# A change to a kernel

A Trainium2 kernel in Tile for eight cores. Each change is traced through the code before it is run; then its result is given, and at the end why.

## The kernel

This version passes the check below. Lines that stand in the diff are not repeated here, as marked.

~~~python
import numpy as np
import ml_dtypes
import concourse.bass as bass
import concourse.tile as tile
from concourse import mybir
from concourse.libnrt import (
    PhysicalAddress,
    get_dma_mask_from_physical,
    logical_to_physical_core_id,
)
F32 = mybir.dt.float32
BF16 = mybir.dt.bfloat16
F16 = mybir.dt.float16
ACT = mybir.ActivationFunctionType
ALU = mybir.AluOpType
AX = mybir.AxisListType
NCORE = 8
NIMG = 8
T = 198
NTOK = NIMG * T
NT = 13
D = 192
HEADS = 12
M16 = 1536.0
def input_shard_spec():
    return {"x": (("core_a", "core_b", "hbm"), None, None, None)}
def _tables():
    ident = np.eye(128, dtype=np.float32)
    inv = 1.0 / 10000.0 ** (np.arange(0, 16, 2, dtype=np.float32) / 16.0)
    fr = np.arange(T, dtype=np.float32)[:, None] * inv[None, :]
    fr = np.repeat(fr, 2, axis=-1)
    blk = np.concatenate([np.cos(fr).T, np.sin(fr).T], 0)
    cs = np.tile(blk, (4, 2)).astype(np.float32)
    dup = np.zeros((128, 128), np.float32)
    for h in range(4):
        for a in range(32):
# ... lines 37 to 201 stand in the diff
                        dst = xT[:, :, t0:t0 + 196].rearrange("p (c i) (y q) -> p c i q y", i=2, y=14)
# ... lines 203 to 221 stand in the diff
            nc.vector.bn_aggr(mv[:r], st[:r])
            u = sp.tile([128, 1], F32, name="u1")
# ... lines 224 to 270 stand in the diff
                        lhsT=ke[g][b:b + 32, h // 4, n * T + hf * 99:n * T + hf * 99 + 99],
                        rhs=qe[g][b:b + 32, h // 4, n * T:(n + 1) * T],
# ... lines 273 to 381 stand in the diff
                    if r == 0:
                        if p == 0:
                            cc.wait_entry_barrier(synchronizes=[])
                        tot = 0
# ... lines 386 to 437 stand in the diff
~~~

## The check

Each version is built for the chip and then run in the instruction-level simulator with its race detector on. The run must end, and the outputs must be finite and agree with the reference within bounds. A version can fail by a data race, a semaphore race, a deadlock, NaN or inf, wrong values, a read of memory that it has not written, or a refusal by the build. The simulator fills memory that was never written with NaN and refuses most reads of bytes that still belong to an earlier tile. Tile gives a tile its slot at its first write; tiles of one tag take their slots in the order in which the code first writes them, while other ready work may be reordered; a deadlock over slots is found when the kernel is built. The race detector takes semaphore waits and drains, with what follows from them, as order. Queue order serves between TensorE's matmuls and transposes, except in the row-tile case below; on another engine it does not order a compute instruction's write after an earlier compute instruction's read, whatever the distance. It also counts as data races, when nothing orders them, two engines on one PSUM bank and 32-partition quadrant, reads included; two matmuls from different row tiles of one tiling mode into one bank and quadrant; and two Pool instructions in which different Q7 cores both read or both write the same 16 partitions, the cores being counted from each operand's start partition. A wait on an engine's compute instruction covers its earlier compute instructions. Most reads of SBUF or PSUM bytes last written under another tensor's name are refused, padding included.

## Change 1, to the kernel above

~~~diff
--- before.py
+++ after.py
@@ -37,165 +37,175 @@
             for b in range(32):
                 if a % 16 == b % 16:
                     dup[h * 32 + a, h * 32 + b] = 1.0
-    sel = np.zeros((128, NTOK), np.float32)
+    sel = np.zeros((3, NTOK), np.float32)
     for i in range(NIMG):
         sel[0, i * T] = 1.0
         sel[1, i * T + 1] = 1.0
         sel[2, i * T + 2:(i + 1) * T] = 1.0
-    bf = np.concatenate([ident, dup, sel], 1).astype(ml_dtypes.bfloat16)
-    return bf, ident.astype(np.float16), cs
+    bf = np.concatenate([ident, dup], 1).astype(ml_dtypes.bfloat16)
+    return bf, sel.astype(ml_dtypes.bfloat16), ident.astype(np.float16), cs
+def rows(t):
+    return min(128, NTOK - t * 128)
 def kernel(tc, ins, outs):
     nc = tc.nc
     ins = {k: v[tuple(slice(None) for _ in v.shape)] for k, v in ins.items()}
     x = ins["x"]
     out = outs[0][:, :, :].flatten_outer_dims()
-    tb, t16, tcs = _tables()
+    tb, tsel, t16, tcs = _tables()
     tb_d = nc.inline_tensor(tb, name="tab_bf")
+    sel_d = nc.inline_tensor(tsel, name="tab_sel")
     t16_d = nc.inline_tensor(t16, name="tab_f16")
     cs_d = nc.inline_tensor(tcs, name="tab_cs")
+    recv = nc.dram_tensor("recv_rows", [(NCORE - 1) * NTOK, D], BF16)
+    PIECES = [(0, 4), (4, 8), (8, 11), (11, 13)]
     with tc.tile_pool(name="const", bufs=1) as cp, \
-            tc.tile_pool(name="ework", bufs=2) as ewp, \
+            tc.tile_pool(name="patch", bufs=1) as xp, \
+            tc.tile_pool(name="work", bufs=2) as wp, \
+            tc.tile_pool(name="ffn", bufs=3) as fp, \
             tc.tile_pool(name="small", bufs=6) as sp, \
-            tc.tile_pool(name="psum", bufs=8, space=bass.MemoryType.PSUM) as pp:
-        patch_pool = tc.tile_pool(name="patch", bufs=1)
-        xp = patch_pool.__enter__()
-        obuf = cp.tile([128, NT, D], BF16, name="obuf")
-        recv = cp.tile([128, NCORE - 1, NT, D], BF16, name="recv")
-        def bank(shape, dt, name):
-            t = pp.tile([128, 2048 // mybir.dt.size(dt)], dt, tag="bank", name=name)
-            return t
-        xg = []
+            tc.tile_pool(name="psum", bufs=1, space=bass.MemoryType.PSUM) as pp:
+        TAGS = {"s": 3, "pv": 1, "ug": 2, "m": 2}
+        def bank(dt, name, tag):
+            return pp.tile([128, 2048 // mybir.dt.size(dt)], dt, tag=tag, bufs=TAGS[tag], name=name)
         PG = [(0, 3), (3, 6), (6, 8)]
-        for g, (ia, ib) in enumerate(PG):
-            P = (ib - ia) * 42
-            xt_ = xp.tile([P, 16 * 224], BF16, name=f"xg{g}")
-            eng = nc.sync if g % 2 == 0 else nc.scalar
-            eng.dma_start(
-                out=xt_[:],
-                in_=x[ia:ib].rearrange("n c (py pi) w -> (n c py) (pi w)", pi=16),
-            )
-            xg.append(xt_)
-        tabs = cp.tile([128, 256 + NTOK], BF16, name="tabs")
-        nc.gpsimd.dma_start(out=tabs[:], in_=tb_d[:, :])
+        xg = [xp.tile([(b - a) * 42, 16 * 224], BF16, name=f"xg{g}") for g, (a, b) in enumerate(PG)]
+        def load_x(g, eng):
+            ia, ib = PG[g]
+            eng.dma_start(out=xg[g][:], in_=x[ia:ib].rearrange("n c (py pi) w -> (n c py) (pi w)", pi=16))
+        tabs = cp.tile([128, 256], BF16, name="tabs")
+        wl = xp.tile([96, 2, 768], BF16, name="wl")
+        wq = xp.tile([96, 6, D], BF16, name="wq")
+        wpj = xp.tile([96, 2, D], BF16, name="wpj")
+        wi = xp.tile([128, 8, D], BF16, name="wi")
+        wo = xp.tile([96, 2, 512], BF16, name="wo")
+        cs = cp.tile([128, 2 * T], F32, name="cs")
+        id16 = cp.tile([128, 128], F16, name="id16")
+        selw = cp.tile([128, D], BF16, name="selw")
+        sel = cp.tile([128, NTOK], BF16, name="sel")
+        wpT = cp.tile([97, 2, D], BF16, name="wpT")
+        gin_b = cp.tile([128, D], BF16, name="gin_b")
+        gout_b = cp.tile([128, 512], BF16, name="gout_b")
+        nc.vector.memset(selw[:], 0.0)
+        nc.vector.memset(sel[:], 0.0)
+        load_x(0, nc.sync)
+        nc.scalar.dma_start(out=tabs[:], in_=tb_d[:, :])
+        nc.scalar.dma_start(out=wl[:], in_=ins["L0_tok_W_lin"].rearrange("(a p) f -> p a f", p=96))
+        nc.sync.dma_start(out=wq[:], in_=ins["L0_attn_w_qkv"].rearrange("(a p) f -> p a f", p=96))
+        nc.gpsimd.dma_start(out=sel[0:3, :], in_=sel_d[:, :])
+        nc.gpsimd.dma_start(out=selw[0:1, :], in_=ins["cls_tok"].flatten_outer_dims())
+        nc.gpsimd.dma_start(out=selw[1:2, :], in_=ins["L0_tok_cls_token"])
+        nc.gpsimd.dma_start(out=selw[2:3, :], in_=ins["L0_tok_b_lin"].unsqueeze(0))
+        nc.scalar.dma_start(out=cs[:], in_=cs_d[:, :])
+        load_x(1, nc.sync)
+        nc.gpsimd.dma_start(out=wpj[:], in_=ins["L0_attn_w_proj"].rearrange("(a p) f -> p a f", p=96))
+        nc.gpsimd.dma_start(out=wpT[96:97, 1, :], in_=ins["L0_attn_b_proj"].unsqueeze(0))
+        nc.gpsimd.dma_start(out=wi[:], in_=ins["L0_ffn_w_in"].rearrange("(a p) f -> p a f", p=128))
+        nc.gpsimd.dma_start(out=wo[:], in_=ins["L0_ffn_w_out"].rearrange("(a p) f -> p a f", p=96))
+        load_x(2, nc.sync)
+        nc.sync.dma_start(out=id16[:], in_=t16_d[:, :])
+        nc.sync.dma_start(out=gin_b[:], in_=ins["L0_ffn_g_in"].unsqueeze(0).broadcast_to((128, D)))
+        nc.sync.dma_start(out=gout_b[:], in_=ins["L0_ffn_g_out"].unsqueeze(0).broadcast_to((128, 512)))
         ident = tabs[:, 0:128]
         dupm = tabs[:, 128:256]
-        sel = tabs[:, 256:256 + NTOK]
-        wl = xp.tile([96, 2, 768], BF16, name="wl")
-        nc.sync.dma_start(out=wl[:], in_=ins["L0_tok_W_lin"].rearrange("(a p) f -> p a f", p=96))
-        wq = xp.tile([96, 6, D], BF16, name="wq")
-        nc.scalar.dma_start(out=wq[:], in_=ins["L0_attn_w_qkv"].rearrange("(a p) f -> p a f", p=96))
-        cs = cp.tile([128, 2 * T], F32, name="cs")
-        nc.gpsimd.dma_start(out=cs[:], in_=cs_d[:, :])
-        id16 = cp.tile([128, 128], F16, name="id16")
-        nc.gpsimd.dma_start(out=id16[:], in_=t16_d[:, :])
-        selw = cp.tile([128, D], BF16, name="selw")
-        nc.vector.memset(selw[:], 0.0)
-        nc.sync.dma_start(out=selw[0:1, :], in_=ins["cls_tok"].flatten_outer_dims())
-        nc.sync.dma_start(out=selw[1:2, :], in_=ins["L0_tok_cls_token"])
-        nc.sync.dma_start(out=selw[2:3, :], in_=ins["L0_tok_b_lin"].unsqueeze(0))
-        wpj = xp.tile([96, 2, D], BF16, name="wpj")
-        nc.scalar.dma_start(out=wpj[:], in_=ins["L0_attn_w_proj"].rearrange("(a p) f -> p a f", p=96))
-        wi = xp.tile([128, 8, D], BF16, name="wi")
-        nc.gpsimd.dma_start(out=wi[:], in_=ins["L0_ffn_w_in"].rearrange("(a p) f -> p a f", p=128))
-        wo = xp.tile([96, 2, 512], BF16, name="wo")
-        nc.gpsimd.dma_start(out=wo[:], in_=ins["L0_ffn_w_out"].rearrange("(a p) f -> p a f", p=96))
-        gin_b = cp.tile([128, D], BF16, name="gin_b")
-        nc.gpsimd.dma_start(out=gin_b[:], in_=ins["L0_ffn_g_in"].unsqueeze(0).broadcast_to((128, D)))
-        gout_b = cp.tile([128, 512], BF16, name="gout_b")
-        nc.gpsimd.dma_start(out=gout_b[:], in_=ins["L0_ffn_g_out"].unsqueeze(0).broadcast_to((128, 512)))
         ex = cp.tile([128, 4], F32, name="ex")
         nc.vector.memset(ex[:, 0:1], 0.5)
         nc.vector.memset(ex[:, 1:2], -0.5)
         nc.vector.memset(ex[:, 2:3], -4.0)
         ones_f = cp.tile([128, 128], F32, name="ones_f")
         nc.vector.memset(ones_f[:], 1.0)
+        obuf = cp.tile([128, NT, D], BF16, name="obuf")
         xT = cp.tile([128, 6, NTOK], BF16, name="xT")
         for i in range(NIMG):
-            nc.gpsimd.memset(xT[:, :, i * T:i * T + 2], 0.0)
+            nc.vector.memset(xT[:, :, i * T:i * T + 2], 0.0)
         zT = cp.tile([96, 2, NTOK], BF16, name="zT")
         h_all = cp.tile([128, NT, D], F32, name="h_all")
         attnT = cp.tile([97, 2, NTOK], BF16, name="attnT")
-        nc.gpsimd.memset(attnT[96:97, 1, :], 1.0)
+        va = [cp.tile([99, 2, HEADS, 17], BF16, name=f"va{s}") for s in range(3)]
         wlT = cp.tile([128, 6, D], BF16, name="wlT")
-        for hf in range(2):
-            ps = bank(None, BF16, "ps_wl")
-            for j in range(3):
-                for a in range(2):
-                    o = (j * 2 + a) * 96
-                    nc.tensor.transpose(ps[:, o:o + 96], wl[:, a, (hf * 3 + j) * 128:(hf * 3 + j + 1) * 128], ident[:96, :96])
-            nc.vector.tensor_copy(wlT[:, hf * 3:hf * 3 + 3, :], ps[:, 0:576].rearrange("p (j f) -> p j f", j=3))
         wqk = cp.tile([96, 2, 768], BF16, name="wqk")
         wv = cp.tile([96, 2, D], BF16, name="wv")
-        for kc in range(2):
-            ps = bank(None, BF16, "ps_wq")
-            for a in range(6):
-                nc.tensor.transpose(ps[:96, a * 96:(a + 1) * 96], wq[:, a, kc * 96:(kc + 1) * 96], ident[:96, :96])
-            src = ps[:96, 0:384].rearrange("p (h d) -> p h d", d=16)
-            srcp = ps[:96, 0:384].rearrange("p (h i two) -> p h i two", i=8, two=2)
-            dst = wqk[:, kc, :].rearrange("p (h e) -> p h e", e=32)
-            dstp = wqk[:, kc, :].rearrange("p (h e i two) -> p h e i two", e=2, i=8, two=2)
-            nc.vector.tensor_copy(dst[:, :, 0:16], src)
-            nc.vector.tensor_scalar(out=dstp[:, :, 1, :, 0], in0=srcp[:, :, :, 1], scalar1=-1.0, scalar2=None, op0=ALU.mult)
-            nc.vector.tensor_copy(dstp[:, :, 1, :, 1], srcp[:, :, :, 0])
-            nc.vector.tensor_copy(wv[:, kc, :], ps[:96, 384:576])
-        wpT = cp.tile([97, 2, D], BF16, name="wpT")
-        nc.sync.dma_start(out=wpT[96:97, 1, :], in_=ins["L0_attn_b_proj"].unsqueeze(0))
-        ps = bank(None, BF16, "ps_wp")
-        for kc in range(2):
-            for a in range(2):
-                o = kc * D + a * 96
-                nc.tensor.transpose(ps[:96, o:o + 96], wpj[:, a, kc * 96:(kc + 1) * 96], ident[:96, :96])
-        nc.vector.tensor_copy(wpT[:96, :, :], ps[:96, 0:2 * D].rearrange("p (k f) -> p k f", k=2))
-        def ternary(w, P, nfree, total, name):
-            red = cp.tile([P, 1], F32, name=name + "red")
-            nc.vector.tensor_reduce(out=red[:], in_=w, axis=AX.XY, op=ALU.add, apply_absolute_value=True)
-            sm = bank(None, F32, name + "sm")
-            nc.tensor.matmul(sm[:, 0:1], lhsT=ones_f[:P, :], rhs=red[:], start=True, stop=True)
-            sd = cp.tile([128, 1], F32, name=name + "sd")
-            nc.vector.tensor_scalar(out=sd[:], in0=sm[:, 0:1], scalar1=1.0 / total, scalar2=1e-5, op0=ALU.mult, op1=ALU.max)
-            sc = cp.tile([128, 1], F32, name=name + "sc")
-            nc.vector.reciprocal(sc[:], sd[:])
-            q = xp.tile([P] + nfree, F32, name=name + "q")
-            nc.gpsimd.tensor_scalar(out=q[:], in0=w, scalar1=sc[:P], scalar2=1.0, op0=ALU.mult, op1=ALU.min)
-            q16 = xp.tile([P] + nfree, F16, name=name + "q16")
-            nc.gpsimd.tensor_scalar(out=q16[:], in0=q[:], scalar1=-1.0, scalar2=M16, op0=ALU.max, op1=ALU.add)
-            return q16, sd
-        qi, sd_i = ternary(wi[:], 128, [8, D], 1024 * D, "wi_")
-        qo, sd_o = ternary(wo[:], 96, [2, 512], 512 * D, "wo_")
         winT = cp.tile([96, 2, 1024], BF16, name="winT")
-        for kc in range(2):
-            ps = bank(None, F16, "ps_wi")
-            for a in range(8):
-                nc.tensor.transpose(ps[:96, a * 128:(a + 1) * 128], qi[:, a, kc * 96:(kc + 1) * 96], id16[:])
-            nc.vector.tensor_scalar(out=winT[:, kc, :], in0=ps[:96, :], scalar1=-M16, scalar2=None, op0=ALU.add)
         woutT = cp.tile([128, 4, D], BF16, name="woutT")
-        ps = bank(None, F16, "ps_wo")
-        for j in range(4):
-            for a in range(2):
-                o = j * D + a * 96
-                nc.tensor.transpose(ps[:, o:o + 96], qo[:, a, j * 128:(j + 1) * 128], id16[:96, :96])
-        nc.vector.tensor_scalar(out=woutT[:], in0=ps[:, 0:768].rearrange("p (j f) -> p j f", j=4), scalar1=-M16, scalar2=None, op0=ALU.add)
-        wsc_i = cp.tile([128, 1], F32, name="wsc_i")
-        nc.vector.tensor_scalar(out=wsc_i[:], in0=sd_i[:], scalar1=1e-5, scalar2=None, op0=ALU.mult)
-        wsc_o = cp.tile([128, 1], F32, name="wsc_o")
-        nc.vector.tensor_scalar(out=wsc_o[:], in0=sd_o[:], scalar1=1e-5, scalar2=None, op0=ALU.mult)
-        def rows(t):
-            return min(128, NTOK - t * 128)
+        wsc = {}
+        def prep_wlin():
+            for hf in range(2):
+                ps = bank(BF16, "ps_wl", "s")
+                for j in range(3):
+                    for a in range(2):
+                        o = (j * 2 + a) * 96
+                        nc.tensor.transpose(ps[:, o:o + 96], wl[:, a, (hf * 3 + j) * 128:(hf * 3 + j + 1) * 128], ident[:96, :96])
+                nc.scalar.copy(wlT[:, hf * 3:hf * 3 + 3, :], ps[:, 0:576].rearrange("p (j f) -> p j f", j=3))
+        def prep_wqkv():
+            for kc in range(2):
+                ps = bank(BF16, "ps_wq", "ug")
+                for a in range(6):
+                    nc.tensor.transpose(ps[:96, a * 96:(a + 1) * 96], wq[:, a, kc * 96:(kc + 1) * 96], ident[:96, :96])
+                src = ps[:96, 0:384].rearrange("p (h d) -> p h d", d=16)
+                srcp = ps[:96, 0:384].rearrange("p (h i two) -> p h i two", i=8, two=2)
+                dst = wqk[:, kc, :].rearrange("p (h e) -> p h e", e=32)
+                dstp = wqk[:, kc, :].rearrange("p (h e i two) -> p h e i two", e=2, i=8, two=2)
+                nc.vector.tensor_copy(dst[:, :, 0:16], src)
+                nc.vector.tensor_scalar(out=dstp[:, :, 1, :, 0], in0=srcp[:, :, :, 1], scalar1=-1.0, scalar2=None, op0=ALU.mult)
+                nc.scalar.copy(dstp[:, :, 1, :, 1], srcp[:, :, :, 0])
+                nc.scalar.copy(wv[:, kc, :], ps[:96, 384:576])
+        def prep_ffn():
+            ps = bank(BF16, "ps_wp", "m")
+            for kc in range(2):
+                for a in range(2):
+                    o = kc * D + a * 96
+                    nc.tensor.transpose(ps[:96, o:o + 96], wpj[:, a, kc * 96:(kc + 1) * 96], ident[:96, :96])
+            nc.scalar.copy(wpT[:96, :, :], ps[:96, 0:2 * D].rearrange("p (k f) -> p k f", k=2))
+            yield
+            q16s = {}
+            for name, w, P, nfree, total in (("i", wi, 128, [8, D], 1024 * D), ("o", wo, 96, [2, 512], 512 * D)):
+                red = cp.tile([P, 1], F32, name="red" + name)
+                junk = xp.tile([P] + nfree, BF16, name="junk" + name)
+                nc.scalar.activation(junk[:], w[:], ACT.Abs, accum_out=red[:])
+                sm = bank(F32, "sm", "m")
+                nc.tensor.matmul(sm[:, 0:1], lhsT=ones_f[:P, :], rhs=red[:], start=True, stop=True)
+                sd = cp.tile([128, 1], F32, name="sd" + name)
+                nc.vector.tensor_scalar(out=sd[:], in0=sm[:, 0:1], scalar1=1.0 / total, scalar2=1e-5, op0=ALU.mult, op1=ALU.max)
+                sc = cp.tile([128, 1], F32, name="sc" + name)
+                nc.vector.reciprocal(sc[:], sd[:])
+                ws = cp.tile([128, 1], F32, name="ws" + name)
+                nc.vector.tensor_scalar(out=ws[:], in0=sd[:], scalar1=1e-5, scalar2=None, op0=ALU.mult)
+                wsc[name] = ws
+                q16 = xp.tile([P] + nfree, F16, name="q16" + name)
+                nc.gpsimd.tensor_scalar(out=q16[:], in0=w[:], scalar1=sc[:P], scalar2=M16, op0=ALU.mult, op1=ALU.add)
+                nc.vector.tensor_scalar(out=q16[:], in0=q16[:], scalar1=M16 - 1.0, scalar2=M16 + 1.0, op0=ALU.max, op1=ALU.min)
+                q16s[name] = q16
+                yield
+            qi, qo = q16s["i"], q16s["o"]
+            for kc in range(2):
+                ps = bank(F16, "ps_wi", "m")
+                for a in range(8):
+                    nc.tensor.transpose(ps[:96, a * 128:(a + 1) * 128], qi[:, a, kc * 96:(kc + 1) * 96], id16[:])
+                nc.vector.tensor_scalar(out=winT[:, kc, :], in0=ps[:96, :], scalar1=-M16, scalar2=None, op0=ALU.add)
+                yield
+            ps = bank(F16, "ps_wo", "m")
+            for j in range(4):
+                for a in range(2):
+                    o = j * D + a * 96
+                    nc.tensor.transpose(ps[:, o:o + 96], qo[:, a, j * 128:(j + 1) * 128], id16[:96, :96])
+            nc.vector.tensor_scalar(out=woutT[:], in0=ps[:, 0:768].rearrange("p (j f) -> p j f", j=4), scalar1=-M16, scalar2=None, op0=ALU.add)
+            yield
         flip = [0]
         def patch_group(g):
             ia, ib = PG[g]
             ni = ib - ia
             P = ni * 42
-            xr = xp.tile([P, 2, 14, 128], BF16, name=f"xr{g}")
             for ih in range(2):
-                nc.vector.tensor_copy(
-                    xr[:, ih].rearrange("p px (pi pj) -> p pi px pj", pj=16),
+                xr = xp.tile([P, 14, 128], BF16, name="xr", tag="xr", bufs=3)
+                eng = nc.gpsimd if (g > 0 and ih == 1) else nc.vector
+                eng.tensor_copy(
+                    xr[:].rearrange("p px (pi pj) -> p pi px pj", pj=16),
                     xg[g][:, ih * 1792:(ih + 1) * 1792].rearrange("p (pi px pj) -> p pi px pj", pi=8, px=14),
                 )
+                yield
                 for ph in range(2):
-                    ps = bank(None, BF16, "ps_x")
+                    ps = bank(BF16, "ps_x", "ug")
                     for k in range(7):
-                        nc.tensor.transpose(ps[:, k * P:(k + 1) * P], xr[:, ih, ph * 7 + k, :], ident[:P, :P])
+                        nc.tensor.transpose(ps[:, k * P:(k + 1) * P], xr[:, ph * 7 + k, :], ident[:P, :P])
                     pv = ps[:, 0:7 * P].rearrange("p (k n c y) -> p k n c y", k=7, n=ni, c=3)
                     for n in range(ni):
                         t0 = (ia + n) * T + 2
@@ -203,19 +213,21 @@
                         d = dst[:, :, ih, ph * 7:ph * 7 + 7, :]
                         s = pv[:, :, n, :, :].rearrange("p k c y -> p c k y")
                         flip[0] ^= 1
-                        if flip[0]:
+                        if flip[0] or g > 0:
+                            nc.scalar.copy(d, s)
+                        else:
                             nc.vector.tensor_copy(d, s)
-                        else:
-                            nc.scalar.copy(d, s)
+                    yield
         def embed_tile(t):
             r = rows(t)
             t0 = t * 128
-            ps = bank(None, F32, "ps_e")
+            ps = bank(F32, "ps_e", "m")
             nc.tensor.matmul(ps[:r, :D], lhsT=sel[:, t0:t0 + r], rhs=selw[:], start=True, stop=False)
             for j in range(6):
                 nc.tensor.matmul(ps[:r, :D], lhsT=xT[:, j, t0:t0 + r], rhs=wlT[:, j, :], start=False, stop=(j == 5))
             h = h_all[:r, t, :]
             nc.scalar.copy(h, ps[:r, :D])
+            yield
             st = sp.tile([128, 6], F32, name="st1")
             nc.vector.bn_stats(st[:r], h)
             mv = sp.tile([128, 2], F32, name="mv1")
@@ -224,47 +236,56 @@
             nc.gpsimd.tensor_scalar(out=u[:r], in0=mv[:r, 1:2], scalar1=1.0, scalar2=1e-5, op0=ALU.mult, op1=ALU.add)
             rs = sp.tile([128, 1], F32, name="rs1")
             nc.gpsimd.tensor_tensor(out=rs[:r], in0=u[:r], in1=ex[:r, 1:2], op=ALU.pow)
-            z = ewp.tile([128, D], BF16, name="z")
+            yield
+            z = fp.tile([128, D], BF16, name="z")
             nc.vector.tensor_scalar(out=z[:r], in0=h, scalar1=mv[:r, 0:1], scalar2=rs[:r], op0=ALU.subtract, op1=ALU.mult)
-            pt = bank(None, BF16, "ps_zt")
+            yield
+            pt = bank(BF16, "ps_zt", "m")
             for kc in range(2):
                 nc.tensor.transpose(pt[:96, kc * 128:kc * 128 + r], z[:r, kc * 96:(kc + 1) * 96], ident[:r, :r])
             nc.vector.tensor_copy(zT[:, :, t0:t0 + r], pt[:96, 0:256].rearrange("p (k q) -> p k q", k=2)[:, :, :r])
-        qe, ke, va = {}, {}, {}
-        for s in range(4):
-            v_ = cp.tile([99, 2, HEADS, 17], BF16, name=f"va{s}")
-            nc.gpsimd.memset(v_[:], 1.0)
-            va[s] = v_
+            yield
+        qe, ke = {}, {}
         def qkv_group(g):
             c0 = g * 2 * T
             N = 2 * T
             q_t = wp.tile([128, 3, N], BF16, name="q_t")
-            k_t = wp.tile([128, 3, N], BF16, name="k_t")
+            k_t = wp.tile([128, 3, N], BF16, name="k_t", bufs=1)
             kd = wp.tile([128, 3, N], BF16, name="kd")
-            for j in range(6):
-                ps = bank(None, F32, "ps_qk")
+            qe[g], ke[g] = q_t, kd
+            for j in (3, 0, 4, 1, 5, 2):
+                ps = bank(F32, "ps_qk", "m")
                 for kc in range(2):
                     nc.tensor.matmul(ps[:, :N], lhsT=wqk[:, kc, j * 128:(j + 1) * 128], rhs=zT[:, kc, c0:c0 + N], start=(kc == 0), stop=(kc == 1))
                 dst = q_t[:, j, :] if j < 3 else k_t[:, j - 3, :]
                 nc.vector.tensor_tensor(out=dst, in0=ps[:, :N], in1=cs[:], op=ALU.mult)
-            for j in range(3):
-                ps = bank(None, F32, "ps_kd")
-                nc.tensor.matmul(ps[:, :N], lhsT=dupm, rhs=k_t[:, j, :], start=True, stop=True)
-                nc.scalar.copy(kd[:, j, :], ps[:, :N])
-            qe[g], ke[g] = q_t, kd
+                yield
+                if j < 3:
+                    ps = bank(F32, "ps_kd", "m")
+                    nc.tensor.matmul(ps[:, :N], lhsT=dupm, rhs=k_t[:, j, :], start=True, stop=True)
+                    nc.scalar.copy(kd[:, j, :], ps[:, :N])
+                    yield
         def attn_image(i):
             g, n = i // 2, i % 2
-            v_ = va[i % 4]
-            ps = bank(None, F32, "ps_v")
+            v_ = va[i % 3]
+            ps = bank(F32, "ps_v", "m")
             for hf in range(2):
                 c0 = i * T + hf * 99
                 for kc in range(2):
                     nc.tensor.matmul(ps[:99, hf * D:(hf + 1) * D], lhsT=zT[:, kc, c0:c0 + 99], rhs=wv[:, kc, :], start=(kc == 0), stop=(kc == 1))
             nc.scalar.copy(v_[:, :, :, 0:16], ps[:99, 0:2 * D].rearrange("p (a h d) -> p a h d", a=2, d=16))
             PT = wp.tile([99, HEADS, 2, T], BF16, name="PT")
+            pv = [None]
+            def pv_head(h):
+                if pv[0] is None:
+                    pv[0] = bank(F32, "ps_pv", "pv")
+                for qt in range(2):
+                    o = qt * 204 + h * 17
+                    for hf in range(2):
+                        nc.tensor.matmul(pv[0][:, o:o + 17], lhsT=PT[:, h, hf, qt * 70:qt * 70 + 128], rhs=v_[:, hf, h, :], start=(hf == 0), stop=(hf == 1))
             for h in range(HEADS):
                 b = 32 * (h % 4)
-                s_ps = bank(None, F32, "ps_s")
+                s_ps = bank(F32, "ps_s", "s")
                 for hf in range(2):
                     nc.tensor.matmul(
                         s_ps[:99, hf * T:(hf + 1) * T],
@@ -273,109 +294,130 @@
                         start=True, stop=True,
                     )
                 nc.scalar.activation(PT[:, h, :, :], s_ps[:99, 0:2 * T].rearrange("p (a q) -> p a q", a=2), ACT.Exp, scale=0.25)
-            pv = bank(None, F32, "ps_pv")
-            for qt in range(2):
-                for h in range(HEADS):
-                    o = qt * 204 + h * 17
-                    for hf in range(2):
-                        nc.tensor.matmul(pv[:, o:o + 17], lhsT=PT[:, h, hf, qt * 70:qt * 70 + 128], rhs=v_[:, hf, h, :], start=(hf == 0), stop=(hf == 1))
-            pvv = pv[:, 0:408].rearrange("p (h e) -> p h e", e=17)
+                if h >= 4:
+                    pv_head(h - 4)
+                yield
+            for h in range(HEADS - 4, HEADS):
+                pv_head(h)
+            yield
+            pvv = pv[0][:, 0:408].rearrange("p (h e) -> p h e", e=17)
             R = wp.tile([128, 24, 1], F32, name="R")
             nc.vector.reciprocal(R[:], pvv[:, :, 16:17])
             at = wp.tile([128, 2, D], BF16, name="at")
             nc.vector.tensor_tensor(out=at[:].rearrange("p a (h d) -> p (a h) d", d=16), in0=pvv[:, :, 0:16], in1=R[:].broadcast_to((128, 24, 16)), op=ALU.mult)
-            pt = bank(None, BF16, "ps_at")
+            yield
+            pt = bank(BF16, "ps_at", "m")
             for kc in range(2):
                 for qt in range(2):
                     o = (kc * 2 + qt) * 128
                     nc.tensor.transpose(pt[:96, o:o + 128], at[:, qt, kc * 96:(kc + 1) * 96], ident[:])
             ptv = pt[:96, 0:512].rearrange("p (k a q) -> p k a q", k=2, a=2)
             nc.vector.tensor_copy(attnT[:96, :, i * T:i * T + 99], ptv[:, :, 0, 0:99])
-            nc.scalar.copy(attnT[:96, :, i * T + 99:(i + 1) * T], ptv[:, :, 1, 29:128])
+            nc.vector.tensor_copy(attnT[:96, :, i * T + 99:(i + 1) * T], ptv[:, :, 1, 29:128])
+            yield
         def ffn_tile(t):
             r = rows(t)
             t0 = t * 128
-            ps = bank(None, F32, "ps_pj")
+            wsc_i, wsc_o = wsc["i"], wsc["o"]
+            ps = bank(F32, "ps_pj", "m")
             nc.tensor.matmul(ps[:r, :D], lhsT=attnT[:96, 0, t0:t0 + r], rhs=wpT[:96, 0, :], start=True, stop=False)
             nc.tensor.matmul(ps[:r, :D], lhsT=attnT[:97, 1, t0:t0 + r], rhs=wpT[:97, 1, :], start=False, stop=True)
-            h1 = wp.tile([128, D], F32, name="h1", bufs=3)
+            h1 = fp.tile([128, D], F32, name="h1")
             nc.vector.tensor_tensor(out=h1[:r], in0=ps[:r, :D], in1=h_all[:r, t, :], op=ALU.add)
+            yield
             st = sp.tile([128, 6], F32, name="st2")
             nc.vector.bn_stats(st[:r], h1[:r])
             mv = sp.tile([128, 2], F32, name="mv2")
             nc.vector.bn_aggr(mv[:r], st[:r])
-            hc = wp.tile([128, D], F32, name="hc")
-            nc.vector.scalar_tensor_tensor(out=hc[:r], in0=h1[:r], scalar=mv[:r, 0:1], in1=gin_b[:r], op0=ALU.subtract, op1=ALU.mult)
-            A = sp.tile([128, 1], F32, name="A1")
-            nc.vector.tensor_reduce(out=A[:r], in_=hc[:r], axis=AX.X, op=ALU.max, apply_absolute_value=True)
             u = sp.tile([128, 1], F32, name="u2")
             nc.gpsimd.tensor_scalar(out=u[:r], in0=mv[:r, 1:2], scalar1=1e-10 * (1 + 1e-6), scalar2=1e-21, op0=ALU.mult, op1=ALU.add)
             tcc = sp.tile([128, 2], F32, name="tcc")
             nc.gpsimd.tensor_tensor(out=tcc[:r], in0=u[:r].broadcast_to((r, 2)), in1=ex[:r, 0:2], op=ALU.pow)
+            hc = fp.tile([128, D], F32, name="hc")
+            nc.vector.scalar_tensor_tensor(out=hc[:r], in0=h1[:r], scalar=mv[:r, 0:1], in1=gin_b[:r], op0=ALU.subtract, op1=ALU.mult)
+            A = sp.tile([128, 1], F32, name="A1")
+            nc.vector.tensor_reduce(out=A[:r], in_=hc[:r], axis=AX.X, op=ALU.max, apply_absolute_value=True)
+            yield
             Bs = sp.tile([128, 1], F32, name="Bs")
             nc.vector.tensor_scalar(out=Bs[:r], in0=A[:r], scalar1=tcc[:r, 0:1], scalar2=1.0 / 127.0, op0=ALU.max, op1=ALU.mult)
             rB = sp.tile([128, 1], F32, name="rB")
             nc.vector.reciprocal(rB[:r], Bs[:r])
+            q1 = fp.tile([128, D], F16, name="q1")
+            nc.vector.tensor_scalar(out=q1[:r], in0=hc[:r], scalar1=rB[:r], scalar2=M16, op0=ALU.mult, op1=ALU.add)
             bet = sp.tile([128, 1], F32, name="bet")
             nc.vector.tensor_scalar(out=bet[:r], in0=Bs[:r], scalar1=tcc[:r, 1:2], scalar2=wsc_i[:r], op0=ALU.mult, op1=ALU.mult)
             hb = sp.tile([128, 1], F32, name="hb")
             nc.vector.tensor_scalar(out=hb[:r], in0=bet[:r], scalar1=0.5, scalar2=None, op0=ALU.mult)
-            q1 = wp.tile([128, D], F16, name="q1")
-            nc.vector.tensor_scalar(out=q1[:r], in0=hc[:r], scalar1=rB[:r], scalar2=M16, op0=ALU.mult, op1=ALU.add)
-            pt = bank(None, F16, "ps_q1")
-            for kc in range(2):
-                nc.tensor.transpose(pt[:96, kc * 128:kc * 128 + r], q1[:r, kc * 96:(kc + 1) * 96], id16[:r, :r])
-            q1T = wp.tile([96, 2, 128], BF16, name="q1T")
-            nc.vector.tensor_scalar(out=q1T[:, :, :r], in0=pt[:96, 0:256].rearrange("p (k q) -> p k q", k=2)[:, :, :r], scalar1=-M16, scalar2=None, op0=ALU.add)
-            up = bank(None, F32, "ps_up")
-            gt = bank(None, F32, "ps_gt")
-            for kc in range(2):
-                nc.tensor.matmul(gt[:r, :], lhsT=q1T[:, kc, :r], rhs=winT[:, kc, 512:1024], start=(kc == 0), stop=(kc == 1))
-            for kc in range(2):
-                nc.tensor.matmul(up[:r, :], lhsT=q1T[:, kc, :r], rhs=winT[:, kc, 0:512], start=(kc == 0), stop=(kc == 1))
-            th = wp.tile([128, 512], F32, name="th")
-            nc.scalar.activation(th[:r], gt[:r, :], ACT.Tanh, scale=hb[:r])
-            y1 = wp.tile([128, 512], F32, name="y1")
-            nc.vector.scalar_tensor_tensor(out=y1[:r], in0=th[:r], scalar=1.0, in1=gt[:r, :], op0=ALU.add, op1=ALU.mult)
-            y2 = wp.tile([128, 512], F32, name="y2")
-            nc.vector.tensor_tensor(out=y2[:r], in0=y1[:r], in1=up[:r, :], op=ALU.mult)
-            sq = wp.tile([128, 512], BF16, name="sq")
-            SS = sp.tile([128, 1], F32, name="SS")
-            nc.scalar.activation(sq[:r], y2[:r], ACT.Square, accum_out=SS[:r])
-            y3 = wp.tile([128, 512], F32, name="y3")
-            nc.gpsimd.tensor_tensor(out=y3[:r], in0=y2[:r], in1=gout_b[:r], op=ALU.mult)
-            A2 = sp.tile([128, 1], F32, name="A2")
-            nc.vector.tensor_reduce(out=A2[:r], in_=y3[:r], axis=AX.X, op=ALU.max, apply_absolute_value=True)
             b4 = sp.tile([128, 1], F32, name="b4")
             nc.gpsimd.tensor_tensor(out=b4[:r], in0=bet[:r], in1=ex[:r, 2:3], op=ALU.pow)
             w2 = sp.tile([128, 1], F32, name="w2")
             nc.gpsimd.tensor_scalar(out=w2[:r], in0=b4[:r], scalar1=4e-16, scalar2=1e30, op0=ALU.mult, op1=ALU.min)
+            yield
+            pt = bank(F16, "ps_q1", "m")
+            for kc in range(2):
+                nc.tensor.transpose(pt[:96, kc * 128:kc * 128 + r], q1[:r, kc * 96:(kc + 1) * 96], id16[:r, :r])
+            q1T = fp.tile([96, 2, 128], BF16, name="q1T")
+            nc.vector.tensor_scalar(out=q1T[:, :, :r], in0=pt[:96, 0:256].rearrange("p (k q) -> p k q", k=2)[:, :, :r], scalar1=-M16, scalar2=None, op0=ALU.add)
+            yield
+            gt = bank(F32, "ps_gt", "ug")
+            up = bank(F32, "ps_up", "ug")
+            for kc in range(2):
+                nc.tensor.matmul(gt[:r, :], lhsT=q1T[:, kc, :r], rhs=winT[:, kc, 512:1024], start=(kc == 0), stop=(kc == 1))
+            for kc in range(2):
+                nc.tensor.matmul(up[:r, :], lhsT=q1T[:, kc, :r], rhs=winT[:, kc, 0:512], start=(kc == 0), stop=(kc == 1))
+            th = fp.tile([128, 512], F32, name="th")
+            nc.scalar.activation(th[:r], gt[:r, :], ACT.Tanh, scale=hb[:r])
+            yield
+            y1 = fp.tile([128, 512], F32, name="y1")
+            nc.vector.scalar_tensor_tensor(out=y1[:r], in0=th[:r], scalar=1.0, in1=gt[:r, :], op0=ALU.add, op1=ALU.mult)
+            y2 = fp.tile([128, 512], F32, name="y2")
+            nc.vector.tensor_tensor(out=y2[:r], in0=y1[:r], in1=up[:r, :], op=ALU.mult)
+            yield
+            sq = fp.tile([128, 512], BF16, name="sq")
+            SS = sp.tile([128, 1], F32, name="SS")
+            nc.scalar.activation(sq[:r], y2[:r], ACT.Square, accum_out=SS[:r])
+            y3 = fp.tile([128, 512], F32, name="y3")
+            nc.gpsimd.tensor_tensor(out=y3[:r], in0=y2[:r], in1=gout_b[:r], op=ALU.mult)
+            yield
             u2 = sp.tile([128, 1], F32, name="u3")
             nc.vector.tensor_scalar(out=u2[:r], in0=SS[:r], scalar1=1e-10 / 512.0, scalar2=w2[:r], op0=ALU.mult, op1=ALU.add)
             tc2 = sp.tile([128, 2], F32, name="tc2")
             nc.gpsimd.tensor_tensor(out=tc2[:r], in0=u2[:r].broadcast_to((r, 2)), in1=ex[:r, 0:2], op=ALU.pow)
+            A2 = sp.tile([128, 1], F32, name="A2")
+            nc.vector.tensor_reduce(out=A2[:r], in_=y3[:r], axis=AX.X, op=ALU.max, apply_absolute_value=True)
+            yield
             Bs2 = sp.tile([128, 1], F32, name="Bs2")
             nc.vector.tensor_scalar(out=Bs2[:r], in0=A2[:r], scalar1=tc2[:r, 0:1], scalar2=1.0 / 127.0, op0=ALU.max, op1=ALU.mult)
             rB2 = sp.tile([128, 1], F32, name="rB2")
             nc.vector.reciprocal(rB2[:r], Bs2[:r])
             gam = sp.tile([128, 1], F32, name="gam")
             nc.vector.tensor_scalar(out=gam[:r], in0=Bs2[:r], scalar1=tc2[:r, 1:2], scalar2=wsc_o[:r], op0=ALU.mult, op1=ALU.mult)
-            q2 = wp.tile([128, 512], F16, name="q2")
+            q2 = fp.tile([128, 512], F16, name="q2")
             nc.gpsimd.tensor_scalar(out=q2[:r], in0=y3[:r], scalar1=rB2[:r], scalar2=M16, op0=ALU.mult, op1=ALU.add)
-            pt2 = bank(None, F16, "ps_q2")
+            yield
+            pt2 = bank(F16, "ps_q2", "m")
             for j in range(4):
                 nc.tensor.transpose(pt2[:, j * 128:j * 128 + r], q2[:r, j * 128:(j + 1) * 128], id16[:r, :r])
-            q2T = wp.tile([128, 4, 128], BF16, name="q2T")
+            q2T = fp.tile([128, 4, 128], BF16, name="q2T")
             nc.scalar.activation(q2T[:, :, :r], pt2[:, 0:512].rearrange("p (j q) -> p j q", j=4)[:, :, :r], ACT.Copy, bias=-M16)
-            po = bank(None, F32, "ps_o")
+            yield
+            po = bank(F32, "ps_o", "m")
             for j in range(4):
                 nc.tensor.matmul(po[:r, :D], lhsT=q2T[:, j, :r], rhs=woutT[:, j, :], start=(j == 0), stop=(j == 3))
             nc.vector.scalar_tensor_tensor(out=obuf[:r, t, :], in0=po[:r, :D], scalar=gam[:r], in1=h1[:r], op0=ALU.mult, op1=ALU.add)
-        pieces = [(0, 4), (4, 8), (8, 11), (11, 13)]
-        nc.gpsimd.memset(recv[:].rearrange("p a t f -> p (a t f)").bitcast(F32), 0.0)
-        with tc.collective(replica_groups=[list(range(8))], shared_outs=[recv[:]], sems=len(pieces)) as cc:
+            yield
+        recv_v = recv[:, :]
+        def rrows(s, a, b):
+            if b == NT:
+                return None
+            return recv_v[s * NTOK + a * 128:s * NTOK + b * 128, :].rearrange("(t p) f -> p t f", p=128)
+        def splits(a, b):
+            if b == NT:
+                return ([(a, 12)] if a < 12 else []) + [(12, 13)]
+            return [(a, b)]
+        with tc.collective(replica_groups=[list(range(8))], shared_outs=[recv_v], sems=len(PIECES)) as cc:
             def send(p):
-                a, b = pieces[p]
+                a, b = PIECES[p]
                 for arm in tc.SwitchCoreId([mybir.EngineType.Pool]):
                     r = arm.logical % 8
                     root = logical_to_physical_core_id(arm.logical - r, arm.node_id_4)
@@ -386,52 +428,113 @@
                         for s in range(1, 8):
                             src = logical_to_physical_core_id(arm.logical + s, arm.node_id_4)
                             tot += get_dma_mask_from_physical(src, root).bit_count()
-                        cc.wait_inc(cc.sems[p], tot, acquire=[recv[:, :, a:b, :]])
+                        tot *= len(splits(a, b))
+                        cc.wait_inc(cc.sems[p], tot, acquire=[recv_v])
                     else:
                         pa = PhysicalAddress.from_phys(root)
-                        cc.remote_dma(
-                            recv[:, r - 1, a:b, :], obuf[:, a:b, :],
-                            remote_sem=cc.sems[p], pid=pa.pnc, routing_id=pa.rid,
-                            dma_engine_mask=get_dma_mask_from_physical(arm.pa.phys, root),
+                        base = (r - 1) * NTOK
+                        for (ta, tb_) in splits(a, b):
+                            if ta == 12:
+                                k = rows(12)
+                                dst = recv_v[base + 1536:base + 1536 + k, :]
+                                src_ap = obuf[:k, 12, :]
+                            else:
+                                dst = recv_v[base + ta * 128:base + tb_ * 128, :].rearrange("(t p) f -> p t f", p=128)
+                                src_ap = obuf[:, ta:tb_, :]
+                            cc.remote_dma(
+                                dst, src_ap,
+                                remote_sem=cc.sems[p], pid=pa.pnc, routing_id=pa.rid,
+                                dma_engine_mask=get_dma_mask_from_physical(arm.pa.phys, root),
+                            )
+            def store_piece(p):
+                a, b = PIECES[p]
+                e = min(b * 128, NTOK)
+                for arm in tc.SwitchCoreId([mybir.EngineType.SP]):
+                    if arm.logical % 8 == 0:
+                        nc.sync.dma_start(
+                            out=out[NTOK:, :].rearrange("(s t) f -> s t f", t=NTOK)[:, a * 128:e, :],
+                            in_=recv_v.rearrange("(s t) f -> s t f", t=NTOK)[:, a * 128:e, :],
                         )
-            def store_recv(p):
-                a, b = pieces[p]
-                for s in range(NCORE):
-                    src = obuf if s == 0 else None
-                    row0 = s * NTOK
-                    eng = nc.sync
-                    bf = min(b, 12)
-                    view = obuf[:, a:bf, :] if s == 0 else recv[:, s - 1, a:bf, :]
-                    eng.dma_start(out=out[row0 + a * 128:row0 + bf * 128, :].rearrange("(t p) f -> p t f", p=128), in_=view)
-                    if b == NT:
-                        r = rows(12)
-                        view = obuf[:r, 12, :] if s == 0 else recv[:r, s - 1, 12, :]
-                        eng.dma_start(out=out[row0 + 12 * 128:row0 + 12 * 128 + r, :], in_=view)
-            nc.gpsimd.memset(obuf[:, 12, :], 0.0)
-            emb_done = 0
-            ffn_done = 0
-            sent = 0
-            for g in range(3):
-                patch_group(g)
-                lim = PG[g][1] * T
-                while emb_done < NT and (emb_done * 128 + rows(emb_done)) <= lim:
-                    embed_tile(emb_done)
-                    emb_done += 1
-            patch_pool.__exit__(None, None, None)
-            work_pool = tc.tile_pool(name="work", bufs=2, reuse_waits="tile")
-            wp = work_pool.__enter__()
-            for g in range(4):
-                qkv_group(g)
-                for n in range(2):
-                    i = 2 * g + n
-                    attn_image(i)
-                    lim = (i + 1) * T
-                    while ffn_done < NT and ffn_done * 128 + rows(ffn_done) <= lim:
-                        ffn_tile(ffn_done)
-                        ffn_done += 1
-                        if ffn_done == pieces[sent][1]:
-                            send(sent)
-                            sent += 1
-            for p in range(len(pieces)):
-                store_recv(p)
-            work_pool.__exit__(None, None, None)
+                for (ta, tb_) in splits(a, b):
+                    if ta == 12:
+                        nc.scalar.dma_start(out=out[1536:NTOK, :], in_=obuf[:rows(12), 12, :])
+                    else:
+                        nc.scalar.dma_start(out=out[ta * 128:tb_ * 128, :].rearrange("(t p) f -> p t f", p=128), in_=obuf[:, ta:tb_, :])
+            def run(gen):
+                for _ in gen:
+                    pass
+            prep_wlin()
+            run(patch_group(0))
+            prep_wqkv()
+            def interleave(*gens):
+                gens = list(gens)
+                while gens:
+                    for g_ in list(gens):
+                        try:
+                            next(g_)
+                        except StopIteration:
+                            gens.remove(g_)
+            interleave(*[embed_tile(t) for t in range(4)])
+            nc.gpsimd.memset(attnT[96:97, 1, :], 1.0)
+            for v_ in va:
+                nc.gpsimd.memset(v_[:], 1.0)
+            run(qkv_group(0))
+            qkv_ready = {0}
+            def prep_thread():
+                yield from prep_ffn()
+                yield from patch_group(1)
+                for t in range(4, 9):
+                    yield from embed_tile(t)
+                yield from qkv_group(1)
+                qkv_ready.add(1)
+                yield from patch_group(2)
+                for t in range(9, 13):
+                    yield from embed_tile(t)
+                yield from qkv_group(2)
+                qkv_ready.add(2)
+                yield from qkv_group(3)
+                qkv_ready.add(3)
+            prep = prep_thread()
+            state = {"prep": True, "next": 0, "done": 0, "sent": 0, "lim": 0}
+            active = []
+            MAXACT = 3
+            def step_prep():
+                if state["prep"]:
+                    try:
+                        next(prep)
+                    except StopIteration:
+                        state["prep"] = False
+            def refill():
+                while len(active) < MAXACT and state["next"] < NT and state["next"] * 128 + rows(state["next"]) <= state["lim"]:
+                    active.append(ffn_tile(state["next"]))
+                    state["next"] += 1
+            rr = [0]
+            def step_ffn():
+                refill()
+                if not active:
+                    return
+                rr[0] = (rr[0] + 1) % len(active)
+                g_ = active[rr[0]]
+                try:
+                    next(g_)
+                except StopIteration:
+                    active.remove(g_)
+                    state["done"] += 1
+                    if state["sent"] < len(PIECES) and state["done"] == PIECES[state["sent"]][1]:
+                        send(state["sent"])
+                        if state["sent"] >= 1:
+                            store_piece(state["sent"] - 1)
+                        state["sent"] += 1
+            for i in range(NIMG):
+                while i // 2 not in qkv_ready:
+                    step_prep()
+                    step_ffn()
+                for _ in attn_image(i):
+                    step_prep()
+                    step_ffn()
+                    if len(active) > 1:
+                        step_ffn()
+                state["lim"] = (i + 1) * T
+            while state["done"] < NT:
+                step_ffn()
+            store_piece(len(PIECES) - 1)
~~~

### Trace

1. Hunks in order.
- Tables: `sel` shrinks to 3 rows in its own DRAM tensor, `tabs` to 256 columns.
- Pools: patch stays open, ffn has bufs=3, and PSUM splits into tags s 3, pv 1, ug 2, m 2.
- Loads: queues move. `gin_b` and `gout_b` go from Pool to SP.
- Weight prep: functions, `prep_ffn` as a generator. `ternary` becomes Abs with `accum_out`, then add M16, then clamp.
- `patch_group`, `embed_tile`, `qkv_group`, `attn_image` and `ffn_tile`: generators with yields. `va` goes from 4 to 3 and `xr` is a shared tag with 3 slots.
- Collective: `recv` moves from SBUF to DRAM, the last piece is sent as two DMAs, the `recv` and `obuf` memsets are gone, and foreign rows are stored on the root only.
- Driver: interleaves prep, attention and up to three FFN tiles.

2. PSUM: 3+1+2+2 = 8 banks of 2 KiB. Widest F16 and BF16 uses: `ps_wi`, 8*128 F16 = 2048 bytes; `ps_x`, 7*126 BF16 = 1764. Both fit one bank.

3. SBUF, bytes per partition. Const: about 69.8 K (xT 19008, h_all 9984, zT and attnT 6336 each, obuf 4992, winT 4096, the rest smaller). Patch: xg 21504, xr 10752, weights 11264, junk and q16 10240, so 53760. Work: PT 19008, q_t and kd 4752 each, k_t 2376, the rest 1728, so about 32.7 K. Ffn: 14080*3 = 42240. Small: 22 tags*6*32 = 4224. Sum about 202.8 K against about 208 KiB. The margin is about 10 K, so it fits.

4. `sel`: DVE zeroes all 128 rows, then DMA fills `sel[0:3, :]`. The matmul over 128 rows reads only defined bytes under the same name; Tile orders the overlapping writes. `selw` is alike. `wpT[96:97, 1, :]` comes by DMA and rows 0..95 by `nc.scalar.copy`, both before `wpT[:97, 1, :]` is read.

5. Does moving `gin_b`/`gout_b` to SP create a cast? The skill's DMA page allows casts on Pool only. Other weights and `x` already go into BF16 tiles over SP and ACT in the passing version, so inputs arrive as BF16. The dtype of these two is not printed, leaving a small remainder.

6. Ternary: `w*sc + 1536` rounds to an integer in F16 (spacing 1 in 1024..2048), then clamps to 1535..1537. Clamping before or after rounding gives the same -1, 0, 1. The Abs sum lands in an F32 `red` over all free elements, and junk is BF16 output only. The in-place DVE clamp is elementwise on identical addresses.

7. Could tag m deadlock? Each m tile is written and read out between the same two yields: `ps_wp`, `sm`, `ps_wi`, `ps_wo`, `ps_e`, `ps_zt`, `ps_qk`, `ps_kd`, `ps_v`, `ps_at`, `ps_pj`, `ps_q1`, `ps_q2`, `ps_o`. A reader may still wait for its destination slot; step 9 covers `q_t`.

8. Tag ug: `gt` and `up` survive one yield. A second tile's `gt`, or a `ps_x` written in between, waits for `y1`/`y2` of the first tile, which need only th and the two banks already held. No cycle. Tag z: four interleaved `embed_tile`s write four z with 3 slots. The fourth waits for tile 0's transpose, which needs only z0 and an m bank, so it can be scheduled ahead.

9. `q_t` and `kd` have 2 slots. Prep yields: prep_ffn 6, patch 6, five embeds 20, qkv(1) 9, so 41; step 42 adds 1 to `qkv_ready`. Images 0 and 1 consume 30, the while loop 12 more. Then patch(2) is 42..47, embeds 48..63, qkv(2) 64..72, inside images 2 and 3 (steps 43..72). Its slot was group 0's, whose last readers in image 1 are already written. qkv(3) runs at 73..81, in image 4, on group 1's slot, finished with image 3. No write is coded ahead of a reader it must outlast.

10. Data coverage. Group 0 patches reach token 594; embeds 0..3 need 512; qkv(0) needs 396. Group 1 reaches 1188; embeds 4..8 need 1152; qkv(1) needs 792. `wsc["i"]` is first read after image 0, when 15 prep steps have run and prep_ffn took 6.

11. PV per head: `start=(hf == 0)` clears the bank's bits, but each 17-column group is closed before the next opens, so its data stays. The score matmuls use row tiles b = 0..96, one bank per head; a bank is reused by another row tile only after its exp has read it.

12. Does `done == PIECES[...]` match the tiles really finished? Rotation begins at `rr`+1, so a later tile may finish first. `ffn_tile` has 11 yields; the 11th step writes `obuf`, the 12th only ends. Tile 0 runs in image 1. Then [1,2]: tile 2 ends at step 23, tile 1 at 24, done = 3. Tile 3 runs alone in image 3, done = 4, and send(0) covers 0..3. Tiles 4,5 in image 4 and 6 in image 5 give done = 7. Then [7,8]: tile 8 ends at step 23, so done = 8 while tile 7 is still active, and send(1) includes tile 7.

13. Is that an unwritten read? Tile 7 took its 11th step at step 22, so its `scalar_tensor_tensor` into `obuf[:r, 7, :]` is already coded and send(1) depends on it. Tile 9 runs in image 7. Then [10,11,12]: tile 11 ends first at step 34, done = 11, and send(2) covers 8..10; tile 10 took its 11th step at 33, so it is written. send(3) comes at done = 13. The counts hold, with a spare step.

14. Exchange. For the last piece the waited total is multiplied by `len(splits(a, b))` = 2, matching two `remote_dma` calls per peer on `cc.sems[3]`. The DMAs share a semaphore, but the full sum is awaited. Peer rows are 11*128+128 = 1536 plus 48 = 1584, so `recv` is fully covered, and `obuf[:k, 12, :]` reads only the 48 written rows, which makes the dropped memset unnecessary.

15. Root store: `store_piece(p)` follows send(p) in code. `acquire=[recv_v]` stands as the writer for the SP read, and rows of later pieces are disjoint from those read. Non-root cores no longer write foreign output rows. Before, they wrote zeros there, which cannot have matched the reference, so values are judged on the root; whether other cores' outputs must be finite is not printed.

16. Weighing: no certain fault is met. The riskiest access is send(1)/send(2) reading tiles 7 and 10 before their generators end, closed by the `obuf` write standing before the last `yield`. Remaining doubt lies in the DRAM `recv` under the collective and in outputs of the other cores. The forecast is that the version passes.

Verdict before the run: it passes the check (chance of passing: 72 in 100).

### Result

The version passed the check.

## Why change 1 passed

A near version produced NaN or inf:

~~~text
concourse.bass_interp.WorkerFailure: Worker process crashed during simulation: 2 (exit code 1), 5 (exit code 1), 6 (exit code 1), 7 (exit code 1)
Worker 2 raised bass_rust.NonfiniteError: recv_rows has 688128 nan elements, 100%
(The other workers' errors are in this exception's `raised`, and on stderr.)
~~~

From that version to this one:

~~~diff
--- before.py
+++ after.py
@@ -450,8 +450,10 @@
                 a, b = PIECES[p]
                 e = min(b * 128, NTOK)
-                nc.sync.dma_start(
-                    out=out[NTOK:, :].rearrange("(s t) f -> s t f", t=NTOK)[:, a * 128:e, :],
-                    in_=recv_v.rearrange("(s t) f -> s t f", t=NTOK)[:, a * 128:e, :],
-                )
+                for arm in tc.SwitchCoreId([mybir.EngineType.SP]):
+                    if arm.logical % 8 == 0:
+                        nc.sync.dma_start(
+                            out=out[NTOK:, :].rearrange("(s t) f -> s t f", t=NTOK)[:, a * 128:e, :],
+                            in_=recv_v.rearrange("(s t) f -> s t f", t=NTOK)[:, a * 128:e, :],
+                        )
                 for (ta, tb_) in splits(a, b):
                     if ta == 12:
~~~

The easiest place to break was the copy from `recv` to the output. `recv` is now a DRAM tensor, and the diff removes the old `nc.gpsimd.memset(recv[:]...)`. In `send`, only the `r == 0` arm announces arrivals with `cc.wait_inc(cc.sems[p], tot, acquire=[recv_v])`. All other arms push into the root's copy, so their own `recv_rows` is never written.

What keeps this right is `if arm.logical % 8 == 0:` around the SP `dma_start`. Only the core whose buffer is filled reads it, and `acquire=[recv_v]` makes that read wait for the count. `wait_inc` by itself holds no engine.

The near version issued the same `dma_start` on every core. Workers 2, 5, 6 and 7 crashed, and the one error printed, worker 2's, is `recv_rows has 688128 nan elements, 100%`. That is 7 senders * 512 rows * 192 columns, one four-tile piece, likely the first. The whole slice is NaN, so nothing had landed there. The deciding rule is the checker's, that unwritten memory holds NaN; the code shows who writes. The near version on a chip was not run.

The trace in hindsight. The forecast was right. Step 15 decided it: it saw that other cores no longer store foreign rows and that `acquire=[recv_v]` orders the root's read. It did not say that `recv` is unwritten on those cores, and step 16 named the `obuf` reads as riskiest instead.

Step 9, "inside images 2 and 3": prep step 42, the first of `patch_group(2)`, falls in the `qkv_ready` loop before image 2. "qkv(3) runs at 73..81, in image 4": step 73 falls in that loop before image 4. Step 12, "Tiles 4,5 in image 4": the `step_ffn` of that same loop pass already takes tile 5's first step before image 4. Step 10, "15 prep steps have run": `step_prep` precedes `step_ffn`, so 16 have. No conclusion changes.

Step 5's guess on dtypes and step 15's doubt about other cores' outputs are settled by the pass.

To carry over. When a gather buffer moves to unfilled DRAM and its memset goes, check that each core reading it is one whose copy the peers write, and that the read waits for the announced count.
